# A change to a kernel

A Trainium2 kernel in Tile for eight cores. Each change is traced through the code before it is run; then its result is given, and at the end why.

## The inputs

From the reference program:

~~~python
kernel_name = 'mk_macaron_d1_jaxref_r8_287038'
~~~

The reference program's inputs, by name, type and shape, before any split over the cores:

~~~text
L0_attn_x: bfloat16 [4, 512, 128]
L0_attn_w_qkv: bfloat16 [384, 128]
L0_attn_w_o: bfloat16 [128, 128]
L0_ffn_Wqkv: bfloat16 [6, 128, 3072]
L0_ffn_q_scale: bfloat16 [6, 64]
L0_ffn_k_scale: bfloat16 [6, 64]
L0_ffn_Wo: bfloat16 [6, 1024, 128]
L0_ffn_ln_g: bfloat16 [6, 128]
L0_ffn_ln_b: bfloat16 [6, 128]
L0_ffn_W1: bfloat16 [6, 128, 682]
L0_ffn_b1: bfloat16 [6, 682]
L0_ffn_W2: bfloat16 [6, 341, 128]
L0_ffn_b2: bfloat16 [6, 128]
~~~

## The kernel

This version passes the check below. Parts that the changes do not touch are left out, as marked.

~~~python
import numpy as np
import ml_dtypes
from concourse import bass, mybir
from concourse.libnrt import (
    PhysicalAddress,
    get_dma_mask_from_physical,
    logical_to_physical_core_id,
)
F32 = mybir.dt.float32
BF = mybir.dt.bfloat16
ACT = mybir.ActivationFunctionType
ALU = mybir.AluOpType
AX = mybir.AxisListType
ET = mybir.EngineType
NB = ml_dtypes.bfloat16
DEPTH, HEADS, DH, W = 6, 16, 64, 32
DIN = 341
def input_shard_spec():
    return {}
def _tables():
    c = {}
    half = np.arange(0, DH, 2, dtype=np.float64)
# ... lines 23 to 30 left out
    R = np.zeros((128, 128), np.float32)
# ... lines 32 to 35 left out
    c["rot"] = R.astype(NB)
    c["eye"] = np.eye(128, dtype=np.float32).astype(NB)
    c["cen"] = (np.eye(128) - 1.0 / 128).astype(NB)
    c["avg"] = np.full((128, 128), 1.0 / 128, np.float32).astype(NB)
    ind = np.zeros((128, 2, 32), np.float32)
    indT = np.zeros((128, 2, 4, 128), np.float32)
    for qk in range(2):
        for hp in range(2):
            ind[64 * hp : 64 * hp + 64, qk, 2 * qk + hp] = 1.0
            for r in range(4):
                indT[32 * r + 2 * qk + hp, qk, r, 64 * hp : 64 * hp + 64] = 1.0
    c["ind"] = ind.reshape(128, 64).astype(NB)
    c["indT"] = indT.reshape(128, 1024).astype(NB)
# ... lines 49 to 52 left out
    NEG = -1e30
    m = np.zeros((128, 2, 4, 32), np.float32)
    for p in range(128):
        jj = p % 64
        for a in range(32):
            if not (a <= jj <= a + 32):
                m[p, :, :, a] = NEG
    m0 = m.copy()
# ... lines 61 to 68 left out
        par[r, :, 2 + (r ^ 1)] = 1.0
    c["par8"] = par
    c["pk0"] = np.concatenate([c.pop(k).reshape(128, -1) for k in ("eye", "avg", "rot")], 1)
    c["pk1"] = np.concatenate([c.pop(k).reshape(128, -1) for k in ("ind", "indT", "mask", "cen", "e3")], 1)
    m8 = c.pop("mask8")
    rot4 = [c.pop(k) for k in ("qc", "qs", "kc", "ks")]
    c["pk2"] = np.stack([np.concatenate([v[r % 2] for v in rot4] + [m8[r]], 1) for r in range(8)])
    c["cst"] = np.repeat(np.array([[0.125, 8.0]], np.float32), DEPTH, 0).astype(NB)
    return c
PE, ACTE, DVE, POOL, SPE = ET.PE, ET.Activation, ET.DVE, ET.Pool, ET.SP
COL = 0.53
NBANK = 8
SLACK = 0.0
def ALT(k):
    return k in ALTS.split()
SEED, AMP = 39, 0.0
PASSES = 4
ZD = ()
ADDG = ()
ALTS = 'zb'
WIN, BIAS0, PAIR, OFF1, FAR = 160.0, 3000.0, False, False, 4500.0
class Op:
    __slots__ = ("i", "eng", "dur", "fn", "deps", "tab", "t0", "banks_new", "banks_use", "lag", "alts", "prio", "start", "end", "bias", "nsucc", "raw")
class Plan:
    def __init__(self):
        self.ops = []
        self.lastw = {}
        self.readers = {}
        self.bank_refs = {}
        self.slot = {}
        self.bias = 0.0
    def op(self, eng, dur, fn, r=(), w=(), tab=None, t0=0.0, lag=0.0, after=(), alts=()):
        o = Op()
        o.alts = {eng: (dur, fn), **{e: (d, f) for e, d, f in alts or ()}}
        o.i, o.eng, o.dur, o.fn, o.tab, o.t0, o.lag, o.bias = len(self.ops), eng, dur, fn, tab, t0, lag, self.bias
        deps = {a.i for a in after if a is not None}
        o.banks_new, o.banks_use = [], []
        self.lastw_before = {k: self.lastw[k] for k in r if k in self.lastw}
        for k in r:
            if k in self.lastw:
                deps.add(self.lastw[k])
        for k in w:
            if k in self.lastw:
                deps.add(self.lastw[k])
            deps.update(self.readers.get(k, ()))
        for k in r:
            self.readers.setdefault(k, set()).add(o.i)
        for k in w:
            self.lastw[k] = o.i
            self.readers[k] = set()
        for k in {*r, *w}:
            if k[0] == "#":
                if k not in self.bank_refs:
                    self.bank_refs[k] = 0
                    o.banks_new.append(k)
                self.bank_refs[k] += 1
                o.banks_use.append(k)
        deps.discard(o.i)
        o.raw = {self.lastw_before[k] for k in r if k in self.lastw_before}
        o.deps = deps
        self.ops.append(o)
        return o
    def schedule(self):
        ops = self.ops
        self.succ = [[] for _ in ops]
        for o in ops:
            for d in o.deps:
                self.succ[d].append(o.i)
        for o in reversed(ops):
            o.prio = o.dur + max([ops[k].prio + self.hop(o, ops[k]) for k in self.succ[o.i]], default=0.0)
        rng = np.random.default_rng(SEED)
        for o in ops:
            o.prio += o.bias + AMP * rng.random()
        best = None
        for _ in range(PASSES):
            order = self.forward()
            if best is None or self.total < best[0]:
                best = (self.total, [o.prio for o in ops])
            late = self.backward()
            for o in ops:
                o.prio = -late[o.i] + AMP * rng.random()
        for o, p in zip(ops, best[1]):
            o.prio = p
        return self.forward()
    def backward(self):
        ops = self.ops
        n = [len(x) for x in self.succ]
        start = [o.start for o in ops]
        eng, dur = [o.eng for o in ops], [o.end - o.start for o in ops]
        end = [o.end for o in ops]
        ready = {e: [o.i for o in ops if not n[o.i] and o.eng == e] for e in (PE, ACTE, DVE, POOL, SPE)}
        free = {e: 0.0 for e in ready}
        avail = [0.0] * len(ops)
        late = [0.0] * len(ops)
        left = len(ops)
        while left:
            pick = None
            for e, lst in ready.items():
                if not lst:
                    continue
                m = min(max(free[e], avail[i]) for i in lst)
                i = max((i for i in lst if max(free[e], avail[i]) <= m + WIN), key=lambda i: end[i])
                st = max(free[e], avail[i])
                if pick is None or st < pick[0]:
# ... lines 173 to 184 left out
    def forward(self):
# ... lines 186 to 197 left out
        rel = {}
        tab = "E"
        left = len(ops)
        order = []
        avail = [o.t0 for o in ops]
        while left:
            best = None
            for e, lst in ready.items():
                cand = []
                for i in lst:
                    o = ops[i]
                    if len(o.alts) > 1:
                        fin = {k: max(free[k], avail[i]) + v[0] for k, v in o.alts.items()}
                        if fin[e] > min(fin.values()) + SLACK:
                            continue
                    sw = 1283.0 if (o.tab and o.tab != tab) else 0.0
                    st = max(free[e], avail[i])
                    if o.banks_new:
                        if len(bank_pool) < len(o.banks_new):
                            continue
                        st = max(st, sorted(bank_free[b] for b in bank_pool)[len(o.banks_new) - 1])
                    cand.append((st, sw, i))
                if not cand:
                    continue
                m = min(c[0] for c in cand)
                st, sw, i = max((c for c in cand if c[0] <= m + WIN), key=lambda c: ops[c[2]].prio)
                if best is None or st < best[0]:
                    best = (st, sw, i, e)
# ... lines 226 to 228 left out
            o = ops[i]
            if o.tab:
                o.lag = o.lag
                if o.tab != tab:
                    tab = o.tab
            o.eng = e
            o.dur, o.fn = o.alts[e]
            o.start = st
            o.end = st + sw + o.dur
            free[e] = o.end
            for k in o.alts:
                ready[k].remove(i)
            if o.banks_new:
                pick = sorted(bank_pool, key=lambda b: bank_free[b])[: len(o.banks_new)]
                for b, k in zip(pick, o.banks_new):
                    self.slot[k] = b
                    bank_pool.remove(b)
            for k in o.banks_use:
                refs[k] -= 1
                rel[k] = max(rel.get(k, 0.0), o.end)
                if not refs[k]:
                    b = self.slot[k]
                    bank_free[b] = rel[k] + 150.0
                    bank_pool.append(b)
            order.append(i)
            left -= 1
            for k in succ[i]:
                avail[k] = max(avail[k], o.end + self.hop(o, ops[k]))
                ndep[k] -= 1
                if not ndep[k]:
                    for e2 in ops[k].alts:
                        ready[e2].append(k)
        self.total = max(o.end for o in ops)
        return [ops[i] for i in order]
    @staticmethod
    def hop(a, b):
        lag = a.lag if a.i in b.raw else 0.0
        if a.eng == b.eng:
            return lag + (60.0 if a.eng == PE else 30.0)
        return lag + (200.0 if a.eng == PE else 160.0)
def _exact_tables():
    half = np.arange(0, DH, 2, dtype=np.float64)
    inv = 1.0 / 10000.0 ** (half / DH)
    t = np.arange(512, dtype=np.float64)
    fr = np.concatenate([inv, inv])[:, None] * t[None, :]
    base = (half + 0.4 * DH) / (1.4 * DH)
    sc = np.concatenate([base, base])[:, None] ** ((t - 256) / (W // 2))[None, :]
    two = lambda a: np.concatenate([a, a], 0)
    rot = np.zeros((128, 128))
    for b in (0, 64):
        for d in range(32):
            rot[b + d + 32, b + d] = -1.0
            rot[b + d, b + d + 32] = 1.0
    blk = np.kron(np.eye(2), np.ones((64, 64)))
    mats = [np.eye(128), np.full((128, 128), 1.0 / 128), np.eye(128) - 1.0 / 128, rot, blk]
    trig = [two(np.cos(fr) * sc), two(np.sin(fr) * sc), two(np.cos(fr) / sc), two(np.sin(fr) / sc)]
    mask = np.full((2, 128, 160), -1e30, np.float32)
# ... lines 286 to 290 left out
def _exact(tc, ins, out, xtabs, wrap):
    nc = tc.nc
    V, A, G, T = nc.vector, nc.scalar, nc.gpsimd, nc.tensor
# ... lines 294 to 296 left out
    with tc.sbuf_pool(name="exact", bufs=1) as sp, tc.psum_pool(name="exactp", bufs=1) as pp, wrap():
        buf = lambda name, shape, dt=BF: sp.tile(shape, dt, name="e_" + name)
        ps = [pp.tile([128, 512], F32, name=f"e_ps{i}") for i in range(8)]
        tb = buf("tb", [128, 640 + 2048])
        mk = buf("mk", [128, 320], F32)
        nc.sync.dma_start(out=tb[:], in_=xtabs[0][:, :])
        nc.sync.dma_start(out=mk[:], in_=xtabs[1][:, :])
        eye, avg, cen, rot, blk = (tb[:, 128 * i : 128 * i + 128] for i in range(5))
        trig = [tb[:, 640 + 512 * i : 1152 + 512 * i] for i in range(4)]
        eps = buf("eps", [128, 1], F32)
# ... lines 307 to 312 left out
        V.memset(zk[:, 0:32], 0.0)
        qh, m1, m2 = buf("qh", [128, 512]), buf("m1", [128, 512], F32), buf("m2", [128, 512], F32)
        wq, wo, w1, w2 = buf("wq", [128, 3072]), buf("wo", [128, 8, 128]), buf("w1", [128, 682]), buf("w2", [128, 3, 128])
        vec, vecf = buf("vec", [128, 12]), buf("vecf", [128, 12], F32)
        V.memset(vec[:], 0.0)
        Va, Vb = buf("va", [128, 4, 1024]), buf("vb", [32, 4, 1024])
        O = buf("O", [128, 4, 1024])
        OT = buf("OT", [128, 8, 128])
# ... lines 321 to 326 left out
        def rsqrt(dst, src, **kw):
            A.activation(dst, src, ACT.Ln, **kw)
            A.activation(dst, dst, ACT.Exp, scale=-0.5)
        def layernorm(dst):
            V.tensor_copy(xb[:], x[:])
            T.matmul(ps[0][:], avg, xb[:], start=True, stop=True)
            V.tensor_tensor(y[:], x[:], ps[0][:], ALU.subtract)
            A.activation(sq[:], y[:], ACT.Square)
            T.matmul(ps[1][:], avg, sq[:], start=True, stop=True)
            rsqrt(r_[:], ps[1][:], bias=eps[:])
            V.tensor_tensor(dst, y[:], r_[:], ALU.mult)
        def shift():
            V.tensor_copy(xs[0:64, 32:544], h[0:64, :])
            V.tensor_copy(xs[64:128, 33:544], h[64:128, 0:511])
# ... lines 341 to 421 left out
        def macaron():
            layernorm(h[:])
            with tc.For_i(0, DEPTH) as l:
                layer(l)
            V.scalar_tensor_tensor(x[:], h[:], 0.5, x[:], ALU.mult, ALU.add)
# ... lines 427 to 450 left out
def kernel(tc, ins, outs):
    nc = tc.nc
    out = outs[0]
    V, A, G, T = nc.vector, nc.scalar, nc.gpsimd, nc.tensor
# ... lines 455 to 461 left out
    ):
        def const(name, shape, dt=BF):
            return cp.tile(shape, dt, name=name)
        scratch = {}
        def tmp(name, shape, dt=BF):
            if name not in scratch:
                scratch[name] = cp.tile(shape, dt, name=name)
            return scratch[name]
        banks = [pp.tile([128, 512], F32, name=f"bank{i}") for i in range(NBANK)]
        pl = Plan()
        op = pl.op
        def B(key):
            return banks[pl.slot[key]]
# ... lines 475 to 477 left out
        C = {}
        def unpack(buf, parts):
            o = 0
            for k, n in parts:
                C[k] = buf[:, o : o + n]
                o += n
# ... lines 484 to 498 left out
        def wload(l):
            def q(k, n):
                return lambda e=nc.sync: e.dma_start(out=Wq[l][:, k : k + n], in_=wqi[l, :, k : k + n])
            yield from ((f"wq{l}", q(1024 * k, 1024)) for k in (1, 0, 2))
            yield f"w1raw{l}", lambda e=nc.sync: e.dma_start(out=W1[l][:, 0:341], in_=w1i[l, :, 0:341])
            yield f"w1raw{l}", lambda e=nc.sync: e.dma_start(out=W1[l][:, 384:725], in_=w1i[l, :, 341:682])
            for j in range(2):
                yield f"wo{l}", lambda e=nc.sync, j=j: e.dma_start(out=Wo[l][:, 4 * j : 4 * j + 4, :], in_=woi[l, 512 * j : 512 * j + 512, :].rearrange("(j p) d -> p j d", p=128))
            yield f"w2{l}", lambda e=nc.sync: e.dma_start(out=W2[l][:, 0:2, :], in_=w2i[l, 0:256, :].rearrange("(j p) d -> p j d", p=128))
            yield f"w2{l}", lambda e=nc.sync: e.dma_start(out=W2[l][0:85, 2, :], in_=w2i[l, 256:341, :])
            yield f"w2{l}", lambda e=nc.sync: e.dma_start(out=W2[l][85:86, 2, :], in_=ins["L0_ffn_b2"][l : l + 1, :])
# ... lines 510 to 565 left out
        xsA = const("xsA", [128, 2, 129])
        xsM = const("xsM", [128, 2, 129])
        xr = const("xr", [128, 2, 129], F32)
        OT = [const(f"OT{t}", [128, 8, 130]) for t in range(2)]
        GT = [const(f"GT{t}", [128, 3, 130]) for t in range(2)]
        VN = [const(f"VN{t}", [128, 16, 65]) for t in range(2)]
        VS = [const(f"VS{t}", [128, 16, 65]) for t in range(2)]
# ... lines 573 to 576 left out
        hin = [[h[:, i : i + 1] for i in range(11)] for h in hcol]
        hmid = [[h[:, 12 + i : 13 + i] for i in range(12)] for h in hcol]
        hK = [[h[:, i, :] for i in range(12)] for h in hKt]
        hV = [[h[32 * (i % 4) : 32 * (i % 4) + 32, i // 4, :] for i in range(12)] for h in hVt]
# ... lines 581 to 589 left out
        RD = const("RD", [128, 384], F32)
# ... lines 591 to 597 left out
        MT = const("MT", [128, 2, 128])
# ... lines 599 to 612 left out
                def f(arr=arr, sc_=sc_, src=src):
                    (V if l == 0 else G).tensor_scalar(arr[l][:], C[src], sc_[:, l : l + 1], None, ALU.mult)
# ... lines 615 to 617 left out
                def f_b(hf=hf, bk=bk):
                    for m in range(3):
                        c = 384 * hf + 128 * m
                        T.matmul(B(bk)[0:3, 0:128], bb3[:, l, m, :], W1[l][:, c : c + 128], start=(m == 0), stop=(m == 2))
# ... lines 622 to 624 left out
        def xin(t):
            ps = B(f"#xT{t}")[:].bitcast(BF)
            T.transpose(ps[:, 64:192], xtok[:, t, :], C["eye"])
            T.transpose(ps[:, 0:1], xhal[t][:], C["eye"][0:1, 0:1])
# ... lines 629 to 635 left out
        def center(u, t, sl, key):
            bk = f"#lm{u}{t}"
            n = sl.stop - sl.start
            d = 70 + n
            op(DVE, d, lambda: V.tensor_copy(lnxb3[:, t, sl], xr[:, t, sl]), r=key, w=[f"lnxb{u}{t}"])
            op(PE, 80, lambda: T.matmul(B(bk)[:, 0:n], C["avg"], lnxb3[:, t, sl], start=True, stop=True), r=[f"lnxb{u}{t}"], w=[bk])
            op(DVE, d, lambda: V.tensor_tensor(lnxc3[:, t, sl], xr[:, t, sl], B(bk)[:, 0:n], ALU.subtract), r=key + [bk], w=[f"lnxc{t}"])
        def rstd(u, t, sl, bias=None):
            bk = f"#lv{u}{t}"
            n = sl.stop - sl.start
            kw = {} if bias is None else {"bias": bias}
            op(ACTE, 190, lambda: A.activation(lnsq3[:, t, sl], lnxc3[:, t, sl], ACT.Square, **kw), r=[f"lnxc{t}"] + ([] if bias is None else ["ov2"]), w=[f"lnsq{t}"])
            op(PE, 80, lambda: T.matmul(B(bk)[:, 0:n], C["avg"], lnsq3[:, t, sl], start=True, stop=True), r=[f"lnsq{t}"], w=[bk])
            op(ACTE, 250, lambda: A.activation(lnr3[:, t, sl], B(bk)[:, 0:n], ACT.Ln, bias=epst[:]), r=[bk], w=[f"lnr{t}"], tab="E")
            op(ACTE, 200, lambda: A.activation(lnr3[:, t, sl], lnr3[:, t, sl], ACT.Exp, scale=-0.5), r=[f"lnr{t}"], w=[f"lnr{t}"], tab="E")
        def boundary_write(t, ov2=None):
            xc, lr = lnxc3, lnr3
            k = [f"lnxc{t}", f"lnr{t}"] + ([] if ov2 is None else ["ov2"])
            def mul(dst, p0, p1, c0, c1):
                if ov2 is None:
                    V.tensor_tensor(dst, xc[p0:p1, t, c0:c1], lr[p0:p1, t, c0:c1], ALU.mult)
                else:
                    V.scalar_tensor_tensor(dst, xc[p0:p1, t, c0:c1], ov2[p0:p1, 1:2], lr[p0:p1, t, c0:c1], ALU.add, ALU.mult)
            op(DVE, 200, lambda: mul(xsA[0:64, t, 0:128], 0, 64, 1, 129), r=k, w=[f"xsA.{t}"])
            op(DVE, 200, lambda: mul(xsA[64:128, t, 1:129], 64, 128, 1, 129), r=k, w=[f"xsA.{t}"])
            op(DVE, 70, lambda: mul(xsA[64:128, t, 0:1], 64, 128, 0, 1), r=k, w=[f"xsA.{t}"])
            if ov2 is not None:
                op(DVE, 70, lambda: V.tensor_scalar(xsA[64:128, t, 0:1], xsA[64:128, t, 0:1], par[64:128, t : t + 1], None, ALU.mult), w=[f"xsA.{t}"])
            op(DVE, 200, lambda: mul(hs[0:64, t, 0:128], 0, 64, 1, 129), r=k, w=[f"hs.{t}"])
            op(DVE, 200, lambda: mul(hs[64:128, t, 1:129], 64, 128, 1, 129), r=k, w=[f"hs.{t}"])
        shared = [h[:] for t in range(2) for h in (hcol[t], hKt[t], hVt[t], every[t])] + [esum[:]]
        with tc.collective(replica_groups=[list(range(8))], shared_outs=shared, sems=73) as cc:
# ... lines 668 to 671 left out
            def pair(arm):
                rank = arm.logical % 8
                peer = logical_to_physical_core_id(arm.logical - rank + (rank ^ 1), arm.node_id_4)
                return rank % 2, int(arm) % 128, peer
            for arm in tc.SwitchCoreId([ET.Pool], n=128):
                odd, me, peer = pair(arm)
                n = bin(get_dma_mask_from_physical(peer, me)).count("1")
                for i in range(12):
                    for t in range(2):
                        if t == 0 and not odd:
                            continue
                        cc.wait_inc(s_kv[t][i], 2 * n, acquire=[hK[t][i], hV[t][i]])
                        cc.wait_inc(s_mid[t][i], n, acquire=[hmid[t][i][64:128, :]])
                        if i < 11:
                            cc.wait_inc(s_tail[t][i], n, acquire=[hin[t][i] if i == 5 else hin[t][i][64:128, :]])
            def p2p(t, sems, moves):
                for arm in tc.SwitchCoreId([ET.Pool], n=128):
                    odd, me, peer = pair(arm)
                    if odd and t == 1:
                        continue
                    to = 1 if odd else t
                    pa = PhysicalAddress.from_phys(peer, node_id=arm.node_id_4)
                    for dst, src in moves(to):
                        cc.remote_dma(dst, src, remote_sem=sems[to], pid=pa.pnc, routing_id=pa.rid,
                                      dma_engine_mask=get_dma_mask_from_physical(me, peer))
            sent, gel = {}, {}
            def tile_layer(t, i, part):
                l = i % DEPTH
                pl.bias = BIAS0 if t == 0 else 0.0
                u = f"{t}.{i}"
                far = [sent[k] for k in (("kv", 1 - t, i),) if t == 1 and k in sent]
                kT = tmp(f"kT{t}", [128, 160, 8])
                qT = tmp(f"qT{t}", [128, 8, 128])
                xs = xsA[:, t, 0:128]
                xk = [f"xsA.{t}"]
                fl = lambda ap: ap.rearrange("p h d -> p (h d)")
                if part == 0:
                    if i not in (0, 6):
                        op(DVE, 60, lambda: V.tensor_copy(xsA[64:128, t, 0:1], hin[t][i - 1][64:128, :]), r=([f"s.tail0.{i-1}"] if t else []), w=xk)
                    v3 = lambda ap: ap[:].rearrange("p (a b) -> p a b", a=4)
                    O = tmp(f"O{t}", [128, 16, 64])
                    po = f"#po.{u}"
                    mk = mask0 if t == 0 else C["mask"]
                    for a in range(2):
                        ua = f"{a}.{u}"
                        rr, ncl = tmp(f"rr{t}{a}", [128, 128]), tmp(f"ncl{t}{a}", [128, 128], F32)
                        n2 = f"#n2{ua}"
                        for qk in range(2):
                            g = 2 * a + qk
                            kind = "qk"[qk]
                            off = 1024 * qk + 512 * a
                            qb, sq, m1, m2, zb = (tmp(f"{nm}{t}{g}", [128, 512]) for nm in ("qb", "sq", "m1", "m2", "zb"))
                            pq, zp = f"#pq{g}.{u}", f"#zp{g}.{u}"
                            def f_pq(off=off, pq=pq):
                                for r in range(4):
                                    T.matmul(B(pq)[:, 128 * r : 128 * r + 128], Wq[l][:, off + 128 * r : off + 128 * r + 128], xs, start=True, stop=True)
                            first = [sent[("S", 0, i)]] if (t == 1 and OFF1 and i % 6 == 0) else []
                            op(PE, 512 * COL, f_pq, r=xk + [f"wq{l}"], w=[pq], after=first)
                            op(ACTE, 478, lambda qb=qb, pq=pq: A.activation(qb[:], B(pq)[:], ACT.Copy), r=[pq], w=[f"qb{t}{g}"],
                               alts=ALT("qb") and [(DVE, 600, lambda qb=qb, pq=pq: V.tensor_copy(qb[:], B(pq)[:]))])
                            op(POOL, 1107, lambda sq=sq, qb=qb: G.tensor_tensor(sq[:], qb[:], qb[:], ALU.mult), r=[f"qb{t}{g}"], w=[f"sq{t}{g}"],
                               alts=ALT("sq") and [(DVE, 336, lambda sq=sq, qb=qb: V.tensor_tensor(sq[:], qb[:], qb[:], ALU.mult)), (ACTE, 478, lambda sq=sq, qb=qb: A.activation(sq[:], qb[:], ACT.Square))])
                            for mm, tbn, nm in ((m1, "c", "m1"), (m2, "s", "m2")):
                                op(DVE, 336, lambda mm=mm, qb=qb, key=kind + tbn: V.tensor_tensor(v3(mm), v3(qb), (Dk[l] if key == "kc" else C[key])[:, 128 * t : 128 * t + 128].unsqueeze(1).to_broadcast([128, 4, 128]), ALU.mult), r=[f"qb{t}{g}"] + ([f"dk{l}"] if kind + tbn == "kc" else []), w=[f"{nm}{t}{g}"])
                            def f_z(qk=qk, m1=m1, m2=m2, zp=zp):
                                Rm = Rk[l] if qk else Rq[l]
                                if g in ADDG:
                                    T.matmul(B(zp)[:], Rm[:], m2[:], start=True, stop=True)
                                    return
                                T.matmul(B(zp)[:], C["eye"] if qk else Dq[l][:], m1[:], start=True, stop=False)
                                T.matmul(B(zp)[:], Rm[:], m2[:], start=False, stop=True)
                            op(PE, (512 if g in ADDG else 1024) * COL, f_z, r=([] if g in ADDG else [f"m1{t}{g}"]) + [f"m2{t}{g}", f"d{kind}{l}", f"r{kind}{l}"], w=[zp])
                            if g in ADDG:
                                op(DVE, 602, lambda zb=zb, zp=zp, m1=m1: V.tensor_tensor(zb[:], B(zp)[:], m1[:], ALU.add), r=[zp, f"m1{t}{g}"], w=[f"zb{t}{g}"])
                            if g not in ZD and g not in ADDG:
                                op(ACTE, 478, lambda zb=zb, zp=zp: A.activation(zb[:], B(zp)[:], ACT.Copy), r=[zp], w=[f"zb{t}{g}"],
                                   alts=ALT("zb") and [(DVE, 600, lambda zb=zb, zp=zp: V.tensor_copy(zb[:], B(zp)[:]))])
                        def f_n2(a=a, n2=n2):
                            for qk in range(2):
                                for r in range(4):
                                    T.matmul(B(n2)[32 * r : 32 * r + 32, 0:128], ind[:, qk, :], scratch[f"sq{t}{2 * a + qk}"][:, 128 * r : 128 * r + 128], start=(qk == 0), stop=(qk == 1))
                        op(PE, 350, f_n2, r=[f"sq{t}{2 * a}", f"sq{t}{2 * a + 1}"], w=[n2])
                        op(DVE, 200, lambda ncl=ncl, n2=n2: V.tensor_scalar(ncl[:], B(n2)[:, 0:128], 1e-24, None, ALU.max), r=[n2], w=[f"ncl{t}{a}"])
                        op(ACTE, 200, lambda ncl=ncl: A.activation(ncl[:], ncl[:], ACT.Ln, scale=65536.0), r=[f"ncl{t}{a}"], w=[f"ncl{t}{a}"], tab="E")
                        op(ACTE, 290, lambda ncl=ncl, rr=rr: A.activation(rr[:], ncl[:], ACT.Exp, scale=-0.5, bias=ln16[:]), r=[f"ncl{t}{a}"], w=[f"rr{t}{a}"], tab="E")
                        for qk in range(2):
                            g = 2 * a + qk
                            rb = f"#rb{g}.{u}"
                            zb = scratch[f"zb{t}{g}"]
                            def f_rb(qk=qk, rb=rb, rr=rr):
                                for r in range(4):
                                    T.matmul(B(rb)[:, 128 * r : 128 * r + 128], indT[:, qk, r, :], rr[:], start=True, stop=True)
                            op(PE, 512 * COL, f_rb, r=[f"rr{t}{a}"], w=[rb])
                            dst = kT[:, 32:160, 4 * a : 4 * a + 4].rearrange("p a j -> p j a") if qk else qT[:, 4 * a : 4 * a + 4, :]
                            zk, zf = (f"#zp{g}.{u}", lambda g=g: v3(B(f"#zp{g}.{u}"))) if g in ZD else (f"zb{t}{g}", lambda zb=zb: v3(zb))
                            op(DVE, 602, lambda dst=dst, rb=rb, zf=zf: V.tensor_tensor(dst, v3(B(rb)), zf(), ALU.mult), r=[rb, zk], w=[f"{'qk'[qk]}T{t}{a}"])
                        if a == 0:
                            for hf in range(2):
                                pv = f"#pv{hf}.{u}"
                                op(PE, 512 * COL, lambda pv=pv, hf=hf: T.matmul(B(pv)[:], xs, Wq[l][:, 2048 + 512 * hf : 2560 + 512 * hf], start=True, stop=True), r=xk + [f"wq{l}"], w=[pv])
                                op(ACTE, 480, lambda hf=hf, pv=pv: A.activation(VN[t][:, 8 * hf : 8 * hf + 8, 0:64], B(pv)[:].rearrange("p (h d) -> p h d", h=8), ACT.Copy), r=[pv], w=[f"VN{t}"],
                                   alts=ALT("vn") and [(DVE, 600, lambda hf=hf, pv=pv: V.tensor_copy(VN[t][:, 8 * hf : 8 * hf + 8, 0:64], B(pv)[:].rearrange("p (h d) -> p h d", h=8)))])
                            op(SPE, 60, lambda: nc.sync.dma_start(out=fl(VS[t][32:128]), in_=fl(VN[t][0:96])), r=[f"VN{t}"], w=[f"VS{t}"], lag=2200)
                    sent[("kv", t, i)] = op(POOL, 200, lambda: p2p(t, [s_kv[0][i], s_kv[1][i]], lambda to: [(hK[to][i], kT[:, 128:160].rearrange("p a j -> p (a j)")), (hV[to][i], fl(VN[t][96:128]))]), r=[f"kT{t}0", f"kT{t}1", f"VN{t}"], w=[f"s.kv{t}.{i}"], lag=FAR)
                    prev = [f"s.kv0.{i}"] if t else []
                    prev += [f"s.{k}{t}.{i-1}" for k in ("kv", "mid", "tail") if i]
                    op(POOL, 340, lambda: G.tensor_copy(kT[:, 0:32].rearrange("p a j -> p (a j)"), hK[t][i]), r=[f"rr{t}0"] + prev, w=[f"kT{t}h"],
                       alts=ALT("kh") and [(DVE, 130, lambda: V.tensor_copy(kT[:, 0:32].rearrange("p a j -> p (a j)"), hK[t][i]))])
                    op(SPE, 60, lambda: nc.sync.dma_start(out=fl(VS[t][0:32]), in_=hV[t][i]), r=[f"VN{t}"] + prev, w=[f"VS{t}h"], lag=2200)
                    for a in range(2):
                        ua = f"{a}.{u}"
                        S = [f"#S{hp}.{ua}" for hp in range(2)]
                        def f_s(a=a, S=S):
                            sv = [B(s)[:, 0:256].rearrange("p (e j q) -> p e j q", e=2, j=4) for s in S]
                            for hp in range(2):
                                T.matmul(B(S[hp])[:, 0:256], C["eye"], mk, start=True, stop=False)
                            for r in range(4):
                                j = 4 * a + r
                                for e in range(2):
                                    for wp in range(2):
                                        for hp in range(2):
                                            w, r0, k0 = 2 * wp + e, 64 * hp, 64 * wp
                                            T.matmul(sv[hp][k0 : k0 + 64, e, r, :], kT[r0 : r0 + 64, 32 * w : 32 * w + 64, j], qT[r0 : r0 + 64, j, 32 * w : 32 * w + 32], start=False, stop=(r == 3 and e == 1))
                        sent[("S", t, i)] = op(PE, 1100, f_s, r=[f"qT{t}{a}", f"kT{t}{a}", f"kT{t}h"], w=S)
                        P = [tmp(f"P{t}{a}{hp}", [128, 2, 4, 32]) for hp in range(2)]
                        for hp in range(2):
                            op(ACTE, 265, lambda hp=hp, P=P, S=S: A.activation(P[hp][:], B(S[hp])[:, 0:256].rearrange("p (e j q) -> p e j q", e=2, j=4), ACT.Exp, scale=8.0), r=[S[hp]], w=[f"P{t}{a}{hp}"], tab="E")
                        AVb = [f"#av{b}.{ua}" for b in range(2)]
                        rd = RD[:, 16 * (2 * i + t) + 8 * a : 16 * (2 * i + t) + 8 * a + 8]
                        def avv(b, AVb=AVb):
                            return B(AVb[b])[:, 0:260].rearrange("p (h d) -> p h d", h=4)
                        def f_av(a=a, P=P, avv=avv):
                            for wp in range(2):
                                for b in range(2):
                                    for dh in range(4):
                                        h = 8 * a + 4 * b + dh
                                        for e in range(2):
                                            w, k0 = 2 * wp + e, 64 * wp
                                            buf = VN[t] if e else VS[t]
                                            T.matmul(avv(b)[32 * w : 32 * w + 32, dh, :], P[h % 2][k0 : k0 + 64, e, h // 2 - 4 * a, :], buf[k0 : k0 + 64, h, :], start=True, stop=True)
                        op(PE, 620, f_av, r=[f"P{t}{a}0", f"P{t}{a}1", f"VN{t}", f"VS{t}", f"VS{t}h"], w=AVb)
                        tps = f"#tp.{ua}"
                        for b in range(2):
# ... lines 815 to 817 left out
                            def f_tp(b=b, h0=h0, tps=tps):
                                for k in range(2):
                                    T.transpose(B(tps)[:].bitcast(BF)[:, 256 * b + 128 * k : 256 * b + 128 * k + 128], O[:, h0 + 2 * k : h0 + 2 * k + 2, :].rearrange("p h d -> p (h d)"), C["eye"])
                            op(PE, 140, f_tp, r=[f"O{t}{a}{b}"], w=[tps])
                        op(ACTE, 478, lambda a=a, tps=tps: A.activation(OT[t][:, 4 * a : 4 * a + 4, 1:129], B(tps)[:].bitcast(BF)[:, 0:512].rearrange("p (j q) -> p j q", j=4), ACT.Copy), r=[tps], w=[f"OT{t}{a}"],
                           alts=ALT("ot") and [(DVE, 600, lambda a=a, tps=tps: V.tensor_copy(OT[t][:, 4 * a : 4 * a + 4, 1:129], B(tps)[:].bitcast(BF)[:, 0:512].rearrange("p (j q) -> p j q", j=4)))])
                        def f_wo(a=a):
                            for j in range(4 * a, 4 * a + 4):
                                T.matmul(B(po)[0:64, 0:129], Wo[l][:, j, 0:64], OT[t][:, j, 1:130], start=(j == 0), stop=(j == 7))
                                T.matmul(B(po)[64:128, 0:129], Wo[l][:, j, 64:128], OT[t][:, j, 0:129], start=(j == 0), stop=(j == 7))
                        op(PE, 380, f_wo, r=[f"OT{t}{a}", f"wo{l}"], w=[po])
                    op(DVE, 203, lambda: V.tensor_tensor(xsM[:, t, :], hs[:, t, :], B(po)[:, 0:129], ALU.add), r=[po, f"hs.{t}"], w=[f"xsM.{t}"])
                    op(DVE, 203, lambda: V.tensor_tensor(hs[:, t, :], hs[:, t, :], B(po)[:, 0:129], ALU.add), r=[po], w=[f"hs.{t}"])
                    op(POOL, 150, lambda: p2p(t, [s_mid[0][i], s_mid[1][i]], lambda to: [(hmid[to][i][64:128, :], xsM[64:128, t, 128:129])]), r=[f"xsM.{t}"], w=[f"s.mid{t}.{i}"], lag=FAR)
                if part == 1:
                    op(DVE, 60, lambda: V.tensor_copy(xsM[64:128, t, 0:1], hmid[t][i][64:128, :]), r=([f"s.mid0.{i}"] if t else []), w=[f"xsM.{t}"])
                    s2, rl, xn = tmp(f"s2{t}", [128, 128]), tmp(f"rl{t}", [128, 128], F32), tmp(f"xn{t}", [128, 128])
                    pc, pv = f"#pc.{u}", f"#pvar.{u}"
                    op(PE, 70, lambda: T.matmul(B(pc)[:, 0:128], C["cen"], xsM[:, t, 0:128], start=True, stop=True), r=[f"xsM.{t}"], w=[pc])
                    op(ACTE, 158, lambda: A.activation(s2[:], B(pc)[:, 0:128], ACT.Square), r=[pc], w=[f"s2{t}"])
                    op(PE, 70, lambda: T.matmul(B(pv)[:, 0:128], C["avg"], s2[:], start=True, stop=True), r=[f"s2{t}"], w=[pv])
                    op(ACTE, 250, lambda: A.activation(rl[:], B(pv)[:, 0:128], ACT.Ln, bias=epst[:]), r=[pv], w=[f"rl{t}"], tab="E")
                    op(ACTE, 200, lambda: A.activation(rl[:], rl[:], ACT.Exp, scale=-0.5), r=[f"rl{t}"], w=[f"rl{t}"], tab="E")
                    op(DVE, 203, lambda: V.tensor_tensor(xn[:], B(pc)[:, 0:128], rl[:], ALU.mult), r=[pc, f"rl{t}"], w=[f"xn{t}"])
                    for hf, nm in ((1, "pg"), (0, "pa")):
                        bk = f"#{nm}.{u}"
                        def f_w1(bk=bk, hf=hf):
                            T.matmul(B(bk)[:, 0:384], brow[:, l, hf, :], C["e3"], start=True, stop=False)
                            for m in range(3):
                                c = 384 * hf + 128 * m
                                T.matmul(B(bk)[:, 128 * m : 128 * m + 128], W1[l][:, c : c + 128], xn[:], start=False, stop=(m == 2))
                        gel[(t, i, nm)] = op(PE, 768 * COL, f_w1, r=[f"xn{t}", f"brow{l}", f"w1g{l}"], w=[bk])
                if part == 2:
                    pg, pa = f"#pg.{u}", f"#pa.{u}"
                    ge = tmp(f"ge{t}", [128, 384])
                    op(ACTE, 375, lambda: A.activation(ge[:], B(pg)[:, 0:384], ACT.Gelu), r=[pg], w=[f"ge{t}"], tab="G", after=[gel[(1, i, "pg")]] if PAIR else [])
                    op(DVE, 469, lambda: V.tensor_tensor(GT[t][:, :, 1:129], B(pa)[:, 0:384].rearrange("p (m q) -> p m q", m=3), ge[:].rearrange("p (m q) -> p m q", m=3), ALU.mult), r=[pa, f"ge{t}"], w=[f"GT{t}"])
                    py = f"#py.{u}"
                    def f_w2():
                        for m in range(3):
                            T.matmul(B(py)[0:64, 0:129], W2[l][:, m, 0:64], GT[t][:, m, 1:130], start=(m == 0), stop=(m == 2))
                            T.matmul(B(py)[64:128, 0:129], W2[l][:, m, 64:128], GT[t][:, m, 0:129], start=(m == 0), stop=(m == 2))
                    op(PE, 300, f_w2, r=[f"GT{t}", f"w2{l}"], w=[py])
                    if i not in (5, 11):
                        op(DVE, 203, lambda: V.tensor_tensor(xsA[:, t, :], hs[:, t, :], B(py)[:, 0:129], ALU.add), r=[py, f"hs.{t}"], w=[f"xsA.{t}"])
                    op(DVE, 203, lambda: V.tensor_tensor(hs[:, t, :], hs[:, t, :], B(py)[:, 0:129], ALU.add), r=[py], w=[f"hs.{t}"])
                    if i not in (5, 11):
                        op(POOL, 150, lambda: p2p(t, [s_tail[0][i], s_tail[1][i]], lambda to: [(hin[to][i][64:128, :], xsA[64:128, t, 128:129])]), r=[f"xsA.{t}"], w=[f"s.tail{t}.{i}"], lag=FAR)
            def block(i0):
                for i in range(i0, i0 + 6):
                    if PAIR:
                        for part in range(3):
                            for t in range(2):
                                tile_layer(t, i, part)
                    else:
                        for t in range(2):
                            for part in range(3):
                                tile_layer(t, i, part)
                    pl.bias = 0.0
                    if i < 5:
                        prep(i + 1)
            def unshift(dst, t, key):
                op(DVE, 200, lambda: V.scalar_tensor_tensor(dst[0:64], hs[0:64, t, 0:128], 0.5, xr[0:64, t, 1:129], ALU.mult, ALU.add), r=[f"hs.{t}", f"xr.{t}"], w=[key])
                op(DVE, 200, lambda: V.scalar_tensor_tensor(dst[64:128], hs[64:128, t, 1:129], 0.5, xr[64:128, t, 1:129], ALU.mult, ALU.add), r=[f"hs.{t}", f"xr.{t}"], w=[key])
# ... lines 882 to 886 left out
            block(0)
            tail, part_, ln1, es2, ssum, ssb, ov2 = (tmp(n, [128, k], d) for n, k, d in (("tail5", 2, BF), ("part", 3, F32), ("ln1", 256, F32), ("es2", 8, F32), ("ssum", 1, F32), ("ssb", 1, BF), ("ov2", 2, F32)))
            for t in range(2):
                unshift(xr[:, t, 1:129], t, f"xr.{t}")
                op(DVE, 60, lambda t=t: V.tensor_copy(tail[:, t : t + 1], xr[:, t, 128:129]), r=[f"xr.{t}"], w=[f"tail5{t}"])
                op(POOL, 150, lambda t=t: p2p(t, [s_tail[0][5], s_tail[1][5]], lambda to: [(hin[to][5], tail[:, t : t + 1])]), r=[f"tail5{t}"], w=[f"s.tail{t}.5"], lag=FAR)
                center("b", t, tokc, [f"xr.{t}"])
                rstd("b", t, tokc)
                op(DVE, 270, lambda t=t: V.scalar_tensor_tensor(ln1[:, 128 * t : 128 * t + 128], lnxc3[:, t, 1:129], 1.0, lnr3[:, t, 1:129], ALU.mult, ALU.mult, accum_out=part_[:, t : t + 1]), r=[f"lnxc{t}", f"lnr{t}"], w=[f"part{t}"])
            op(DVE, 60, lambda: V.tensor_tensor(part_[:, 2:3], part_[:, 0:1], part_[:, 1:2], ALU.add), r=["part0", "part1"], w=["part"])
            for k, rhs in ((0, "eye"), (1, "cen")):
                op(PE, 60, lambda k=k, rhs=rhs: T.matmul(B(f"#woT{k}")[:, 0:128], wmo[:], C[rhs], start=True, stop=True), w=[f"#woT{k}"], t0=60000)
                op(DVE, 200, lambda k=k: V.tensor_copy(woT[:, k, :], B(f"#woT{k}")[:, 0:128]), r=[f"#woT{k}"], w=[f"woT{k}"])
                op(PE, 60, lambda k=k: T.matmul(B(f"#MT{k}")[:, 0:128], wmv[:], woT[:, k, :], start=True, stop=True), r=[f"woT{k}"], w=[f"#MT{k}"])
                op(DVE, 200, lambda k=k: V.tensor_copy(MT[:, k, :], B(f"#MT{k}")[:, 0:128]), r=[f"#MT{k}"], w=["MT"])
            def f_gather():
                inc = cc.remote_dma_broadcast_einops(esum[:], part_[:, 2:3], remote_sem=s_sum, repeat="R p f -> S p (R f)")
                cc.wait_inc(s_sum, inc, acquire=[esum[:]])
            op(POOL, 300, f_gather, r=["part", "s.tail0.5", "s.tail1.5"], w=["esum"], lag=2500)
            for t in range(2):
                op(DVE, 70, lambda t=t: V.tensor_scalar(xr[:, t, 0:1], hin[t][5], par[:, t : t + 1], None, ALU.mult), r=["s.tail0.5", "s.tail1.5"], w=[f"xrh.{t}"])
# ... lines 908 to 910 left out
            def f_mo():
                for k in range(2):
                    T.matmul(B("#mo")[:, k : k + 1], MT[:, k, :], ssb[:], start=True, stop=True)
# ... lines 914 to 929 left out
                def f_out(t=t):
                    inc = cc.remote_dma_broadcast_einops(every[t][:], mine[:, 128 * t : 128 * t + 128 + t], remote_sem=s_out[t], repeat="R p f -> S p R f")
                    cc.wait_inc(s_out[t], inc, acquire=[every[t][:]])
# ... lines 933 to 953 left out
~~~

## The check

Each version is built for the chip and then run in the instruction-level simulator with its race detector on. The run must end, and the outputs must be finite and agree with the reference within bounds. A version can fail by a data race, a semaphore race, a deadlock, NaN or inf, wrong values, a read of memory that it has not written, or a refusal by the build. The simulator fills memory that was never written with NaN and refuses most reads of bytes that still belong to an earlier tile. Tile gives a tile its slot at its first write; tiles of one tag take their slots in the order in which the code first writes them, while other ready work may be reordered; a deadlock over slots is found when the kernel is built. The race detector takes semaphore waits and drains, with what follows from them, as order. Queue order serves between TensorE's matmuls and transposes, except in the row-tile case below; on another engine it does not order a compute instruction's write after an earlier compute instruction's read, whatever the distance. It also counts as data races, when nothing orders them, two engines on one PSUM bank and 32-partition quadrant, reads included; two matmuls from different row tiles of one tiling mode into one bank and quadrant; and two Pool instructions in which different Q7 cores both read or both write the same 16 partitions, the cores being counted from each operand's start partition. A wait on an engine's compute instruction covers its earlier compute instructions. Most reads of SBUF or PSUM bytes last written under another tensor's name are refused, padding included.

## Change 1, to the kernel above

~~~diff
--- before.py
+++ after.py
@@ -81,14 +81,15 @@
 SLACK = 0.0
 def ALT(k):
     return k in ALTS.split()
-SEED, AMP = 39, 0.0
+SEED, AMP = 4, 0.0
 PASSES = 4
+OWN = 500.0
 ZD = ()
-ADDG = ()
-ALTS = 'zb'
-WIN, BIAS0, PAIR, OFF1, FAR = 160.0, 3000.0, False, False, 4500.0
+ADDG = (1,)
+ALTS = 'vn kh'
+WIN, BIAS0, PAIR, OFF1, FAR = 160.0, 5000.0, False, False, 4500.0
 class Op:
-    __slots__ = ("i", "eng", "dur", "fn", "deps", "tab", "t0", "banks_new", "banks_use", "lag", "alts", "prio", "start", "end", "bias", "nsucc", "raw")
+    __slots__ = ("i", "eng", "dur", "fn", "deps", "tab", "t0", "banks_new", "banks_use", "lag", "rl", "alts", "prio", "start", "end", "bias", "nsucc", "raw")
 class Plan:
     def __init__(self):
         self.ops = []
@@ -97,8 +98,10 @@
         self.bank_refs = {}
         self.slot = {}
         self.bias = 0.0
-    def op(self, eng, dur, fn, r=(), w=(), tab=None, t0=0.0, lag=0.0, after=(), alts=()):
+    def op(self, eng, dur, fn, r=(), w=(), tab=None, t0=0.0, lag=0.0, after=(), alts=(), near=()):
+        r = [*r, *near]
         o = Op()
+        o.rl = {self.lastw[k]: OWN for k in near if k in self.lastw}
         o.alts = {eng: (dur, fn), **{e: (d, f) for e, d, f in alts or ()}}
         o.i, o.eng, o.dur, o.fn, o.tab, o.t0, o.lag, o.bias = len(self.ops), eng, dur, fn, tab, t0, lag, self.bias
         deps = {a.i for a in after if a is not None}
@@ -262,7 +265,7 @@
         return [ops[i] for i in order]
     @staticmethod
     def hop(a, b):
-        lag = a.lag if a.i in b.raw else 0.0
+        lag = b.rl.get(a.i, a.lag) if a.i in b.raw else 0.0
         if a.eng == b.eng:
             return lag + (60.0 if a.eng == PE else 30.0)
         return lag + (200.0 if a.eng == PE else 160.0)
@@ -707,7 +710,7 @@
                 fl = lambda ap: ap.rearrange("p h d -> p (h d)")
                 if part == 0:
                     if i not in (0, 6):
-                        op(DVE, 60, lambda: V.tensor_copy(xsA[64:128, t, 0:1], hin[t][i - 1][64:128, :]), r=([f"s.tail0.{i-1}"] if t else []), w=xk)
+                        op(DVE, 60, lambda: V.tensor_copy(xsA[64:128, t, 0:1], hin[t][i - 1][64:128, :]), r=([f"s.tail0.{i-1}"] if t else []), w=xk, near=[f"s.tail{t}.{i - 1}"])
                     v3 = lambda ap: ap[:].rearrange("p (a b) -> p a b", a=4)
                     O = tmp(f"O{t}", [128, 16, 64])
                     po = f"#po.{u}"
@@ -733,7 +736,7 @@
                                alts=ALT("sq") and [(DVE, 336, lambda sq=sq, qb=qb: V.tensor_tensor(sq[:], qb[:], qb[:], ALU.mult)), (ACTE, 478, lambda sq=sq, qb=qb: A.activation(sq[:], qb[:], ACT.Square))])
                             for mm, tbn, nm in ((m1, "c", "m1"), (m2, "s", "m2")):
                                 op(DVE, 336, lambda mm=mm, qb=qb, key=kind + tbn: V.tensor_tensor(v3(mm), v3(qb), (Dk[l] if key == "kc" else C[key])[:, 128 * t : 128 * t + 128].unsqueeze(1).to_broadcast([128, 4, 128]), ALU.mult), r=[f"qb{t}{g}"] + ([f"dk{l}"] if kind + tbn == "kc" else []), w=[f"{nm}{t}{g}"])
-                            def f_z(qk=qk, m1=m1, m2=m2, zp=zp):
+                            def f_z(g=g, qk=qk, m1=m1, m2=m2, zp=zp):
                                 Rm = Rk[l] if qk else Rq[l]
                                 if g in ADDG:
                                     T.matmul(B(zp)[:], Rm[:], m2[:], start=True, stop=True)
@@ -775,24 +778,26 @@
                     sent[("kv", t, i)] = op(POOL, 200, lambda: p2p(t, [s_kv[0][i], s_kv[1][i]], lambda to: [(hK[to][i], kT[:, 128:160].rearrange("p a j -> p (a j)")), (hV[to][i], fl(VN[t][96:128]))]), r=[f"kT{t}0", f"kT{t}1", f"VN{t}"], w=[f"s.kv{t}.{i}"], lag=FAR)
                     prev = [f"s.kv0.{i}"] if t else []
                     prev += [f"s.{k}{t}.{i-1}" for k in ("kv", "mid", "tail") if i]
-                    op(POOL, 340, lambda: G.tensor_copy(kT[:, 0:32].rearrange("p a j -> p (a j)"), hK[t][i]), r=[f"rr{t}0"] + prev, w=[f"kT{t}h"],
+                    op(POOL, 340, lambda: G.tensor_copy(kT[:, 0:32].rearrange("p a j -> p (a j)"), hK[t][i]), r=[f"rr{t}0"] + prev, w=[f"kT{t}h"], near=[f"s.kv{t}.{i}"],
                        alts=ALT("kh") and [(DVE, 130, lambda: V.tensor_copy(kT[:, 0:32].rearrange("p a j -> p (a j)"), hK[t][i]))])
-                    op(SPE, 60, lambda: nc.sync.dma_start(out=fl(VS[t][0:32]), in_=hV[t][i]), r=[f"VN{t}"] + prev, w=[f"VS{t}h"], lag=2200)
+                    op(SPE, 60, lambda: nc.sync.dma_start(out=fl(VS[t][0:32]), in_=hV[t][i]), r=[f"VN{t}"] + prev, w=[f"VS{t}h"], lag=2200, near=[f"s.kv{t}.{i}"])
                     for a in range(2):
                         ua = f"{a}.{u}"
                         S = [f"#S{hp}.{ua}" for hp in range(2)]
-                        def f_s(a=a, S=S):
+                        def f_s(halo, a=a, S=S):
                             sv = [B(s)[:, 0:256].rearrange("p (e j q) -> p e j q", e=2, j=4) for s in S]
-                            for hp in range(2):
-                                T.matmul(B(S[hp])[:, 0:256], C["eye"], mk, start=True, stop=False)
+                            if not halo:
+                                for hp in range(2):
+                                    T.matmul(B(S[hp])[:, 0:256], C["eye"], mk, start=True, stop=False)
                             for r in range(4):
                                 j = 4 * a + r
-                                for e in range(2):
-                                    for wp in range(2):
-                                        for hp in range(2):
-                                            w, r0, k0 = 2 * wp + e, 64 * hp, 64 * wp
-                                            T.matmul(sv[hp][k0 : k0 + 64, e, r, :], kT[r0 : r0 + 64, 32 * w : 32 * w + 64, j], qT[r0 : r0 + 64, j, 32 * w : 32 * w + 32], start=False, stop=(r == 3 and e == 1))
-                        sent[("S", t, i)] = op(PE, 1100, f_s, r=[f"qT{t}{a}", f"kT{t}{a}", f"kT{t}h"], w=S)
+                                for w in (0,) if halo else (3, 1, 2):
+                                    for hp in range(2):
+                                        wp, e, r0 = w // 2, w % 2, 64 * hp
+                                        k0 = 64 * wp
+                                        T.matmul(sv[hp][k0 : k0 + 64, e, r, :], kT[r0 : r0 + 64, 32 * w : 32 * w + 64, j], qT[r0 : r0 + 64, j, 32 * w : 32 * w + 32], start=False, stop=(r == 3 and w in (0, 2)))
+                        op(PE, 900, lambda f_s=f_s: f_s(False), r=[f"qT{t}{a}", f"kT{t}{a}"], w=S)
+                        sent[("S", t, i)] = op(PE, 220, lambda f_s=f_s: f_s(True), r=[f"qT{t}{a}", f"kT{t}{a}", f"kT{t}h"] + S, w=S)
                         P = [tmp(f"P{t}{a}{hp}", [128, 2, 4, 32]) for hp in range(2)]
                         for hp in range(2):
                             op(ACTE, 265, lambda hp=hp, P=P, S=S: A.activation(P[hp][:], B(S[hp])[:, 0:256].rearrange("p (e j q) -> p e j q", e=2, j=4), ACT.Exp, scale=8.0), r=[S[hp]], w=[f"P{t}{a}{hp}"], tab="E")
@@ -830,7 +835,7 @@
                     op(DVE, 203, lambda: V.tensor_tensor(hs[:, t, :], hs[:, t, :], B(po)[:, 0:129], ALU.add), r=[po], w=[f"hs.{t}"])
                     op(POOL, 150, lambda: p2p(t, [s_mid[0][i], s_mid[1][i]], lambda to: [(hmid[to][i][64:128, :], xsM[64:128, t, 128:129])]), r=[f"xsM.{t}"], w=[f"s.mid{t}.{i}"], lag=FAR)
                 if part == 1:
-                    op(DVE, 60, lambda: V.tensor_copy(xsM[64:128, t, 0:1], hmid[t][i][64:128, :]), r=([f"s.mid0.{i}"] if t else []), w=[f"xsM.{t}"])
+                    op(DVE, 60, lambda: V.tensor_copy(xsM[64:128, t, 0:1], hmid[t][i][64:128, :]), r=([f"s.mid0.{i}"] if t else []), w=[f"xsM.{t}"], near=[f"s.mid{t}.{i}"])
                     s2, rl, xn = tmp(f"s2{t}", [128, 128]), tmp(f"rl{t}", [128, 128], F32), tmp(f"xn{t}", [128, 128])
                     pc, pv = f"#pc.{u}", f"#pvar.{u}"
                     op(PE, 70, lambda: T.matmul(B(pc)[:, 0:128], C["cen"], xsM[:, t, 0:128], start=True, stop=True), r=[f"xsM.{t}"], w=[pc])
~~~

### Trace

1. Hunks in order.
   - Constants: `SEED` 4 (with `AMP` 0.0 it multiplies to nothing), new `OWN`, `ADDG = (1,)`, `ALTS = 'vn kh'`, `BIAS0` 5000.
   - `Op` gets slot `rl`; `Plan.op` gets `near`, appended to `r`, with a per-edge lag.
   - `hop` uses that lag.
   - The `xsA` column copy from `hin` gets `near=[s.tail{t}.{i-1}]`.
   - `f_z` binds `g=g`.
   - Halo copies `hK`->`kT` and `hV`->`VS` get `near=[s.kv{t}.{i}]`.
   - `f_s` is split into a body op and a halo op on the same two `#S` banks.
   - The `xsM` column copy from `hmid` gets `near=[s.mid{t}.{i}]`.
   - No tile is added, and no semaphore or shape changes.

2. Plan machinery. `o.rl` is read only through `b.rl.get(a.i, a.lag)`, and every op sets it. `r = [*r, *near]` accepts the lists and tuples passed. `near` is filtered by `if k in self.lastw`, and it can only name earlier ops, so the dependency graph stays acyclic. The keys exist: `s.tail{t}.{i-1}` is written for i-1 not in (5, 11), and the copy is skipped for i in (0, 6). `s.kv` is written by the p2p op just above, and `s.mid` at the end of part 0. `alts=ALT("zb") and [...]` becomes False, which `alts or ()` absorbs.

3. `ADDG = (1,)`. g=1 means a=0, qk=1, the key half. Does the math hold? Before, `zp = eye*m1 + Rk*m2`. Now `f_z` issues only `T.matmul(B(zp)[:], Rm[:], m2[:], start=True, stop=True)`, and `V.tensor_tensor(zb[:], B(zp)[:], m1[:], ALU.add)` adds m1. For qk=1 the first stationary operand was `C["eye"]`, so the sum is the same. A query index would have lost `Dq`, but 1 is not one. m1 already carries `Dk[l]`.

4. Is `g` right when `f_z` runs? Ops run after scheduling, when the enclosing `g` has its final value 3. Without the binding, `g in ADDG` would be false for g=1 and m1 would be counted twice. `def f_z(g=g, ...)` closes this. The add has one PSUM input, the other in SBUF, and a bf16 SBUF output; the Trainium skill's PSUM page allows VectorE one PSUM tensor input. `zb` has one writer per g, since the ACT copy is guarded by `g not in ADDG`. m1 is in the add's `r`, so the next layer's m1 write follows it.

5. `vn` on DVE: `V.tensor_copy(VN[t][:, 8*hf:8*hf+8, 0:64], B(pv)...)` writes the same bytes as the ACT form, and `hf`, `pv` are bound. `kh` on DVE copies 32*8 = 256 elements per partition, contiguous, all 128 partitions. DVE already reads received `hin` and `hmid`, so consuming an acquired buffer there is not a new kind of access; `kT`, `t`, `i` belong to one `tile_layer` call.

6. Does the body of `f_s` touch halo columns? Window w reads `kT[..., 32w:32w+64]`: w=3 is 96:160, w=1 is 32:96, w=2 is 64:128, w=0 is 0:64. Halo columns are 0:32, so only w=0 needs them, and that op keeps `kT{t}h` in `r`. Columns 32:160 come under `kT{t}{a}`, which both ops read; the next layer's writes therefore wait for both, and the next halo copy waits for the halo op.

7. Accumulation. The mask matmul `start=True` covers 128 partitions by 256 columns in each bank, in the body only. Regions: w=0 is (k0=0, e=0), w=1 (0, 1), w=2 (64, 0), w=3 (64, 1); all four are met once per r. No second `start=True` falls between body and halo, because the bank stays referenced: body, halo and exp count three uses of `#S`. The bits thus remain set and the halo adds onto the mask.

8. Stop flags: `r == 3 and w in (0, 2)`. For partitions 64:128 the body's last is w=2; for 0:64 it is the halo's w=0. Could a `start=False` matmul after a stop in the same bank be refused? The earlier loop also stopped at wp=0, e=1 and then wrote wp=1 in the same bank, so the situation is not new. On the trn2 chip itself `stop` has no effect by the skill's PSUM page, which does not settle a refusal by the simulator.

9. Row tiles. hp fixes both r0 = 64*hp and bank `S[hp]`, so bank S[0] meets only row tile 0 and S[1] only row tile 64, in body and halo alike. Interleaved foreign matmuls write other banks. The exps read `S[hp]` after the halo op, the last writer of the key, so no PE write overlaps the ACT read.

10. Bank allocation in `forward`. The body now holds two banks while the halo waits for `s.kv{t}.{i}`, which needs `kT{t}1` and `VN{t}`; these need more banks. Can the pool starve? Two a=0 bodies hold 4 of 8. The pending a=1 ops `pq`, `zp`, `n2`, `rb`, `pv` each take one bank and free it through a reader that needs no further bank. All 8 would be held, for one, with four bodies placed and a `pv` matmul still waiting, yet `pv` is ready as soon as `xs` and `wq` are, long before `kT{t}1`. Starvation looks remote; parts of `forward` are left out.

11. Cross-core waiting. Even t=0 sends to odd t=0, odd t=0 to even t=1, even t=1 to odd t=1. A plan is safe in this respect if each receive stands after the peer's send in the common op order. Even t=1 receives from odd t=0: `s.kv0.i`, `s.tail0.i-1` and `s.mid0.i` were already in `r`. Odd t=0 and t=1 receive from the even core's same t: `near` now adds exactly `s.kv{t}.{i}`, `s.mid{t}.{i}`, `s.tail{t}.{i-1}`. So a DVE halo copy that blocks its queue cannot stand before the send that it needs. The edges only tighten order.

12. Numbers: the g=1 sum takes fp32 PSUM plus the same bf16 m1 and rounds once to bf16, as before. Space is unchanged.

13. Weighing. Riskiest are the bodies that hold `#S` banks early, closed by the short one-bank chains of step 10, and the halo accumulation, closed by `r=[..., kT{t}h] + S, w=S`. No fault was found in the printed lines; the forecast is a pass, with residual doubt about the left-out scheduling lines.

Verdict before the run: it passes the check (chance of passing: 86 in 100).

### Result

The version passed the check.

## Why change 1 passed

A near version read memory that it had not written, or went out of bounds:

~~~text
concourse.bass_interp.WorkerFailure: Worker process crashed during simulation: 1 (exit code 1), 2 (exit code 1), 3 (exit code 1), 4 (exit code 1), 5 (exit code 1), 6 (exit code 1), 7 (exit code 1), 8 (exit code 1)
Worker 1 raised RuntimeError: Attempt to read data for sbuf tensor m111_7060 (id: 154) accessed memory that's uninitialized
(The other workers' errors are in this exception's `raised`, and on stderr.)
~~~

From that version to this one:

~~~diff
--- before.py
+++ after.py
@@ -737,5 +737,5 @@
                             for mm, tbn, nm in ((m1, "c", "m1"), (m2, "s", "m2")):
                                 op(DVE, 336, lambda mm=mm, qb=qb, key=kind + tbn: V.tensor_tensor(v3(mm), v3(qb), (Dk[l] if key == "kc" else C[key])[:, 128 * t : 128 * t + 128].unsqueeze(1).to_broadcast([128, 4, 128]), ALU.mult), r=[f"qb{t}{g}"] + ([f"dk{l}"] if kind + tbn == "kc" else []), w=[f"{nm}{t}{g}"])
-                            def f_z(qk=qk, m1=m1, m2=m2, zp=zp):
+                            def f_z(g=g, qk=qk, m1=m1, m2=m2, zp=zp):
                                 Rm = Rk[l] if qk else Rq[l]
                                 if g in ADDG:
~~~

The place where change 1 could most easily have broken is `f_z` for g=1. The functions run only after scheduling, when the enclosing `g` has its last value, 3. Reading that value, `g in ADDG` with `ADDG = (1,)` would be false, and `f_z` would issue `T.matmul(B(zp)[:], C["eye"] if qk else Dq[l][:], m1[:], start=True, stop=False)`. The op's `r` list is built at once, with g=1: `([] if g in ADDG else [f"m1{t}{g}"])` leaves m1 out. So the plan would not hold the PE op behind the DVE op that writes m1, and the PE op could be placed before it.

The binding `def f_z(g=g, ...)` makes the function and its `r` list agree: only m2 is read there, and m1 enters in the DVE add, whose `r` names it.

The near version differs in that binding alone. Its message names `m111_7060`, which is `m1` with t=1, g=1, as uninitialized. The add waits for m1, so the reader is the unbound `f_z`. The rule is the code's late binding; the refusal of unwritten bytes is the simulator's. What a chip would do there is not run.

The trace in hindsight. The forecast was right, and step 4 decided it: it found that `g` ends at 3 and that `g=g` closes the gap. Its stated consequence, that m1 "would be counted twice", is incomplete: that holds only if m1 is already written. Since the op's `r` drops m1 for g=1, the near run met an unwritten m1 first. Step 10 lists `pv` among the a=1 ops, but the code creates it under `if a == 0`; its bank argument does not turn on that. Step 9 says that each `#S` bank meets one row tile only, which leaves out the mask matmul: with `C["eye"]` it takes all 128 rows into both banks, as it did before the change. Step 10 rested partly on left-out lines of `forward` and called starvation remote; the pass settles that this plan was built and ran to its end in the simulator. It also settles there the doubts about the stop flags (step 8) and the cross-core order (step 11).

To carry over. When functions are queued and run later, check that every loop variable that they test is bound at definition and that the dependency list, evaluated at once, takes the same branch; a mismatch can drop the wait for an operand that is still read.
